# A change to a kernel

A Trainium2 kernel in raw Bass. Each change is traced through the code before it is run; then its result is given, and at the end why.

## The inputs

From the reference program:

~~~python
kernel_name = 'mk_cond_resid_d1_seqx_r2_8d1098'
_drawn_inputs = setup_inputs
def setup_inputs(seed: int=0):
    np.random.seed(seed)
    _w = jnp.asarray
    def _rec_inputs():
        import jax
        import jax.numpy as jnp
        _rk = jax.random.key(seed)
        x = -0.0003929 + 0.9999 * jax.random.normal(jax.random.fold_in(_rk, 1), (64, 128, 2048), jnp.float32)
        _lenS = 128 - jax.random.randint(jax.random.fold_in(_rk, 7), (64,), 0, max(1, 128 // 4) + 1, jnp.int32)
        _lenS2 = 128 - jax.random.randint(jax.random.fold_in(_rk, 8), (64,), 0, max(1, 128 // 4) + 1, jnp.int32)
        itok_B_8_3872 = jax.random.randint(jax.random.fold_in(_rk, 11), (64,), 8, 3873, jnp.int32)
        return (x, itok_B_8_3872)
    x, itok_B_8_3872 = _rec_inputs()
    def _L0_cond_setup():
        import math
        import jax, jax.numpy as jnp
        import numpy as np
        H, N, B, L = (128, 64, 16, 2048)
        DT_MIN, DT_MAX = (0.001, 0.1)
        def _get_kernel(log_dt, C, log_A_real, A_imag, length):
            Cc = C[..., 0] + 1j * C[..., 1]
            dt = jnp.exp(log_dt)
            A = -jnp.exp(log_A_real) + 1j * A_imag
            dtA = A * dt[:, None]
            P = dtA[:, :, None] * jnp.arange(length, dtype=jnp.float32)
            Cs = Cc * (jnp.exp(dtA) - 1.0) / A
            K = 2.0 * jnp.einsum('hn,hnl->hl', Cs, jnp.exp(P)).real
            return K
        key = jax.random.key(seed)
        ks = jax.random.split(key, 6)
        u = jax.random.normal(ks[0], (B, H, L), dtype=jnp.float32)
        length = jax.random.randint(ks[1], (B,), 0, L)
        log_dt = jax.random.uniform(ks[2], (H,), dtype=jnp.float32) * (math.log(DT_MAX) - math.log(DT_MIN)) + math.log(DT_MIN)
        C = jax.random.normal(ks[3], (H, N, 2), dtype=jnp.float32)
        log_A_real = jnp.log(0.5 * jnp.ones((H, N), dtype=jnp.float32))
        A_imag = math.pi * jnp.broadcast_to(jnp.arange(N, dtype=jnp.float32), (H, N))
        D = jax.random.normal(ks[4], (H,), dtype=jnp.float32)
        return {'u': u, 'length': length, 'log_dt': log_dt, 'C': C, 'log_A_real': log_A_real, 'A_imag': A_imag, 'D': D}
    _L0_cond_all = _L0_cond_setup()
    _L0_cond_in = {k: v for k, v in _L0_cond_all.items() if k in ('log_dt', 'C', 'log_A_real', 'A_imag', 'D')}
    del _L0_cond_all
    return {'x': x, 'itok_B_8_3872': itok_B_8_3872, 'L0_cond_log_dt': _L0_cond_in['log_dt'], 'L0_cond_C': _L0_cond_in['C'], 'L0_cond_log_A_real': _L0_cond_in['log_A_real'], 'L0_cond_A_imag': _L0_cond_in['A_imag'], 'L0_cond_D': _L0_cond_in['D']}
def setup_inputs(seed=0):
    import zlib
    import numpy as np
    out = dict(_drawn_inputs(seed))
    spreads = {'L0_cond_log_A_real': (-0.6931471824645996, 0.2)}
    factors = {}
    for name, (base, spread) in spreads.items():
        noise = np.random.default_rng([zlib.crc32(name.encode()), seed]).standard_normal(out[name].shape)
        drawn = base * np.exp(spread * noise) if base else spread * noise
        out[name] = jnp.asarray(drawn.astype(out[name].dtype))
    for name, factor in factors.items():
        out[name] = (out[name] * factor).astype(out[name].dtype)
    return out
~~~

## The kernel

This version passes the check below. Parts that the changes do not touch are left out, as marked.

~~~python
import math
from contextlib import ExitStack
import concourse.bass as bass
from concourse import mybir
ALU = mybir.AluOpType
ACT = mybir.ActivationFunctionType
F32 = mybir.dt.float32
F32R = mybir.dt.float32r
I32 = mybir.dt.int32
B, H, L, N = 64, 128, 2048, 64
P = 128
BLK = 128
CHUNK = 2 * BLK
HALF = L // 2
CPH = HALF // CHUNK
NC = 2 * CPH
SQ = 16
SLOTS = 6
GROUPS = H // SLOTS
KROW = 384
PAD = BLK - 1
POWERS = [2 ** k for k in range(11)]
NPOW = len(POWERS)
R_POW = POWERS.index(CHUNK)
A_POW = POWERS.index(SQ)
EVERY = (NC - 1) * B
XSPLIT = 40
BANKS = 6
STEPS = [("Y1", 8), ("Y1", 12), ("bsel", 8), ("bsel", 12), ("Y1", 0), ("Y1", 4),
         ("B1", 8), ("B1", 12), ("B2", 8), ("B2", 12), ("Y2", 0), ("Y2", 4), ("Y2", 8), ("Y2", 12),
         ("bsel", 0), ("bsel", 4), ("X1", 8), ("X2", 8), ("X1", 12), ("X2", 12),
         ("B1", 0), ("B1", 4), ("B2", 0), ("B2", 4), ("K", 0), ("K", 4), ("K", 8), ("K", 12),
         ("X1", 0), ("X2", 0), ("X1", 4), ("X2", 4), ("R", 0), ("R", 4)]
T_BSEL = STEPS.index(("bsel", 4))
T_K = STEPS.index(("K", 0))
T_R = STEPS.index(("R", 0))
T_END = len(STEPS)
WARM_TABLES, WARM_LOOP, WARM_SCAN = 32, 18, 10
BY_VECTOR = [20, 21, 23, 26, 29, 31, 33]
def s4d_kernel(nc, x, length, log_dt, C, log_A_real, A_imag, D, out):
    ctx = ExitStack()
    with ctx:
        def sb(name, shape, dt=F32):
            return ctx.enter_context(nc.sbuf_tensor(name, shape, dt))
        def sem(name):
            return ctx.enter_context(nc.semaphore(name))
        krows = nc.dram_tensor("krows", [H, KROW], F32)
# ... lines 48 to 50 left out
        dall = sb("dall", [P, H])
# ... lines 52 to 58 left out
        lre_flat = sb("lre", [P, NPOW * N])
        NY = sb("NY", [P, SQ, 3, N])
        NR = sb("NR", [P, 3, 4, N])
        ksb = sb("ksb", [P, SQ, P])
        ident = sb("ident", [P, P])
        W1 = sb("W1", [P, 2, H, SQ])
        W2 = sb("W2", [P, 2, H, SQ])
        B1 = sb("B1", [P, H, SQ])
        B2 = sb("B2", [P, H, SQ])
        q1 = sb("q1", [P, NPOW * N])
        q2 = sb("q2", [P, NPOW * N])
        q3 = sb("q3", [P, NPOW * N])
        q4 = sb("q4", [P, NPOW * N])
        RV = sb("RV", [P, H, 8])
        bsel = sb("bsel", [P, H, SQ])
        tick = sb("tick", [P, 2])
        zpad = sb("zpad", [P, PAD])
        mask = sb("mask", [P, HALF], I32)
# ... lines 77 to 93 left out
        traw = [sb(f"traw{i}", [P, CHUNK]) for i in range(2)]
        thi = [sb(f"thi{i}", [P, CHUNK], F32R) for i in range(2)]
        tlo = [sb(f"tlo{i}", [P, CHUNK], F32R) for i in range(2)]
        npn = NPOW * N
        def view(t, a=0):
            return t[:, a:a + npn].rearrange("p (k n) -> p k n", n=N)
        arg = view(q4)
        lre = view(lre_flat[:])
        NB = room[:].rearrange("p s t -> p (s t)").rearrange("p (i c n) -> p i c n", i=SQ, n=N)
        NX = xall[:, 3:SLOTS, :].rearrange("p s t -> p (s t)").rearrange("p (i c n) -> p i c n", i=SQ, n=N)
        w2_flat = W2[:].rearrange("p a h i -> p (a h i)")
        mag, sn, sh = (view(w2_flat, q * npn) for q in range(3))
        ang, lim = view(wide), view(wide, npn)
        whole = wide[:, 2 * npn:3 * npn]
        def bank(name):
            return ctx.enter_context(nc.psum_tensor(name, [P, 512], F32))
        xt = [bank("xt_even"), bank("xt_odd")]
        vb = [bank(f"v{i}") for i in range(2)]
        yb = [[bank(f"y{i}{k}") for k in range(2)] for i in range(2)]
        pro = [vb[0], vb[1], yb[0][0], yb[0][1], yb[1][0], yb[1][1]]
        l1r, norm, g_re, g_im, t1, t2, t3 = (small[:, i, :] for i in range(7))
        ar, ai = ex0[:, 1:1 + N], aim[:]
        s_prm = sem("s_prm")
# ... lines 117 to 119 left out
        s_dve = sem("s_dve")
# ... lines 121 to 128 left out
        s_nb = sem("s_nb")
        s_ny = sem("s_ny")
        s_nx = sem("s_nx")
        s_nxp = sem("s_nxp")
        s_yneg = sem("s_yneg")
        s_xneg = sem("s_xneg")
        s_bdup = sem("s_bdup")
        s_fill = [sem(f"s_fill{b}") for b in range(BANKS)]
        s_free = [sem(f"s_free{b}") for b in range(BANKS)]
        s_rot = sem("s_rot")
        s_kfin = sem("s_kfin")
# ... lines 140 to 164 left out
        s_uod = sem("s_uod")
# ... lines 166 to 172 left out
        s_thi = sem("s_thi")
        s_tlo = sem("s_tlo")
# ... lines 175 to 177 left out
        o_v = out.rearrange("b h (m f t) -> h f b m t", f=2, t=CHUNK)
        def groups(eng, body):
            for j in range(SLOTS):
                body(0, j)
            with eng.Fori(1, GROUPS - 1) as g:
                for j in range(SLOTS):
                    body(g, j)
            for h in range((GROUPS - 1) * SLOTS, H):
                body(h // SLOTS, h % SLOTS)
        def e_bank(j):
            return yb[(j + 1) % 2][1][:, 0:2 * P]
        def on(g, j, d):
            return g + (j + d) // SLOTS, (j + d) % SLOTS
        def chan(g, j):
            return g * SLOTS + j
        def chunks(t):
            return t[:, 0:NC * B].rearrange("p (c b) -> p c b", b=B)
        def exists(g, j, d):
            return not isinstance(g, int) or 0 <= chan(g, j) + d < H
        def half(n):
            return slice(SQ // 2, SQ) if n == 0 else slice(0, SQ // 2)
        def level(eng, link, table, re, im, first, temps, k, lo=0, hi=N):
            m = 2 ** k
            old, new = slice(SQ - m, SQ), slice(SQ - 2 * m, SQ - m)
            c, s = (t[:, first + k, lo:hi].unsqueeze(1).broadcast_to([P, m, hi - lo]) for t in (lre, lim))
            rc, is_, rs, ic = (t[:, 0:(hi - lo) * m].rearrange("p (m n) -> p m n", m=m) for t in temps)
            eng.tensor_tensor(rc, table[:, old, re, lo:hi], c, ALU.mult)
            eng.tensor_tensor(is_, table[:, old, im, lo:hi], s, ALU.mult)
            eng.tensor_tensor(rs, table[:, old, re, lo:hi], s, ALU.mult)
            link(eng.tensor_tensor(ic, table[:, old, im, lo:hi], c, ALU.mult))
            eng.tensor_tensor(table[:, new, re, lo:hi], rc, is_, ALU.subtract)
            return eng.tensor_tensor(table[:, new, im, lo:hi], rs, ic, ALU.add)
        def minus(eng, table, n):
            return eng.tensor_scalar(table[:, half(n), 2, :], table[:, half(n), 0, :], -1.0, None, ALU.mult)
        def filled(eng, t):
            eng.wait_ge(s_fill[t % BANKS], t // BANKS + 1)
        def four(t):
            return pro[t % BANKS][:].rearrange("p (i h) -> p i h", h=H)
        def place(t):
            table, i = STEPS[t]
            if table == "K":
                return ksb[:, i:i + 4, :]
            whole = {"Y1": W1[:, 1], "Y2": W2[:, 1], "X1": W1[:, 0], "X2": W2[:, 0], "B1": B1[:], "B2": B2[:],
                     "bsel": bsel[:], "R": RV[:]}[table]
            return whole[:, :, i:i + 4].rearrange("p h i -> p i h")
        block = ctx.enter_context(nc.Block())
        @block.sync
        def _(sp):
# ... lines 226 to 228 left out
            sp.dma_start(aim[:], A_imag).then_inc(s_ca, 16)
            sp.dma_start(dall[:], D.rearrange("(a h) -> a h", a=1).broadcast_to([P, H])).then_inc(s_len, 16)
            for f in range(2):
                sp.dma_start(ilen[f * B:(f + 1) * B, :], length.rearrange("(b a) -> b a", a=1)).then_inc(s_len, 16)
# ... lines 233 to 241 left out
            def load_t(g, j):
                src = bass.AP(krows.ap().tensor, chan(g, j) * KROW, [[1, P], [1, CHUNK]])
                sp.dma_start(traw[j % 2][:], src).then_inc(s_t[j % 2], 16)
            for j in range(3):
                load_x(0, j)
# ... lines 247 to 256 left out
            def slot(g, j):
                h = chan(g, j)
                if exists(g, j, 3):
                    if exists(g, j, -3):
                        sp.wait_ge(s_out[(j + 3) % SLOTS], 32 * on(g, j, 3)[0])
                    load_x(*on(g, j, 3))
                if exists(g, j, 2):
                    sp.wait_ge(s_intra, h + 1)
                    load_t(*on(g, j, 2))
                if exists(g, j, -1):
                    sp.wait_ge(s_pred, 2 * h)
                    store(*on(g, j, -1))
# ... lines 269 to 277 left out
        def _(pool):
            done = [0]
            def link(ins):
                done[0] += 1
                ins.then_inc(s_gp, 1)
                pool.wait_ge(s_gp, done[0])
# ... lines 284 to 295 left out
            link(pool.tensor_tensor(t2, ai, ai, ALU.mult))
            pool.tensor_tensor(norm, t1, t2, ALU.add).then_inc(s_norm, 1)
            link(pool.tensor_tensor(t3, c_im, ai, ALU.mult))
            link(pool.tensor_tensor(g_re, c_re, ar, ALU.mult))
# ... lines 300 to 306 left out
            pool.memset(NB[:, SQ - 1, 1, :], 1.0)
            link(pool.memset(NB[:, SQ - 1, 2, :], 0.0))
            pool.wait_ge(s_lam, 1)
            room_x = W1[:, 0].rearrange("p h i -> p (h i)")
            temps = [room_x[:, q * SQ // 2 * N:(q + 1) * SQ // 2 * N] for q in range(4)]
            link(level(pool, link, NB, 1, 2, 0, temps, 0))
            link(level(pool, link, NB, 1, 2, 0, temps, 1))
            level(pool, link, NB, 1, 2, 0, temps, 2).then_inc(s_nb, 1)
            pool.wait_ge(s_nb, 1)
            level(pool, link, NB, 1, 2, 0, temps, 3).then_inc(s_nb, 1)
            pool.wait_ge(s_nx, 1)
            part = SQ // 2 * (N - XSPLIT)
            temps = [wide[:, a:a + part] for a in (0, part, 2 * npn, 2 * npn + part)]
            level(pool, link, NX, 0, 1, A_POW, temps, 3, XSPLIT, N).then_inc(s_nxp, 1)
            for t in range(T_R - BANKS, T_R):
                pool.wait_ge(s_free[t % BANKS], t // BANKS + 1)
            def f_low(g, j):
                pool.wait_ge(s_fhi, chan(g, j) + 1)
                if exists(g, j, -2):
                    pool.wait_ge(s_y, 2 * chan(g, j) - 2)
                pool.tensor_tensor(flo[j % 2][:], pf[j % 2][:, 1, ::-1], fhi[j % 2][:].bitcast(F32),
                                   ALU.subtract).then_inc(s_flo, 1)
            def t_low(g, j):
                pool.wait_ge(s_thi, chan(g, j) + 1)
                pool.tensor_tensor(tlo[j % 2][:], traw[j % 2][:, ::-1], thi[j % 2][:].bitcast(F32),
                                   ALU.subtract).then_inc(s_tlo, 1)
            def channel(g, j):
                h, k = chan(g, j), j % 2
                w1 = W1[:, :, h].unsqueeze(3).broadcast_to([P, 2, SQ, SQ])
                w2 = W2[:, :, h].unsqueeze(3).broadcast_to([P, 2, SQ, SQ])
                b1 = B1[:, h].unsqueeze(1).unsqueeze(1).broadcast_to([P, 2, SQ, SQ])
                b2 = B2[:, h].unsqueeze(1).unsqueeze(1).broadcast_to([P, 2, SQ, SQ])
                if exists(g, j, -1):
                    pool.wait_ge(s_pf, h)
                pool.tensor_tensor(tw1[:], w1, b1, ALU.mult).then_inc(s_gpa, 1)
                pool.tensor_tensor(tw2[:], w2, b2, ALU.mult).then_inc(s_gpa, 1)
                if exists(g, j, -2):
                    f_low(*on(g, j, -2))
                    pool.wait_ge(s_et, h - 1)
                    pool.wait_ge(s_flo, h - 1)
                pool.wait_ge(s_gpa, 2 * h + 2)
                pool.tensor_tensor(pf[k][:], tw1[:].rearrange("p a b c -> p a (b c)"),
                                   tw2[:].rearrange("p a b c -> p a (b c)"), ALU.subtract).then_inc(s_pf, 1)
                if exists(g, j, -2):
                    t_low(*on(g, j, -2))
            groups(pool, channel)
            for h in (H - 2, H - 1):
# ... lines 354 to 356 left out
        def _(act):
            def copy(dst, src):
                return act.activation(dst, src, ACT.Copy)
            def x_high(g, j):
                act.wait_ge(s_tr, 2 * chan(g, j) + 1)
                copy(uhi[j % 3][:], xt[0][:]).then_inc(s_uhi, 1)
            def x_odd(g, j):
                act.wait_ge(s_tr, 2 * chan(g, j) + 2)
                copy(uod[j % 3][:], xt[1][:]).then_inc(s_uod, 1)
            act.wait_ge(s_arg, 1)
            for k in range(1, len(POWERS[::2])):
                act.activation(arg[:, k, :], arg[:, 0, :], ACT.Copy, scale=float(POWERS[2 * k])).then_inc(s_arg, 1)
            x_high(0, 0)
            x_odd(0, 0)
            act.wait_ge(s_ang, 1)
            flat = ang.rearrange("p k n -> p (k n)")
            act.activation(sn.rearrange("p k n -> p (k n)"), flat, ACT.Sin)
            act.activation(sh.rearrange("p k n -> p (k n)"), flat, ACT.Sin, scale=0.5).then_inc(s_sin, 1)
            act.wait_ge(s_lam, 1)
            copy(NX[:, SQ - 1, 0, :], lre[:, 0, :])
            copy(NX[:, SQ - 1, 1, :], lim[:, 0, :]).then_inc(s_xini, 1)
            def outer(n):
                act.wait_ge(s_nb, n + 1)
                copy(NB[:, half(n), 0, :], NB[:, half(n), 1, :]).then_inc(s_bdup, 1)
                copy(NB[:, half(n), 3, :], NB[:, half(n), 2, :]).then_inc(s_bdup, 1)
            def take(first, last):
                for t in range(first, last + 1):
                    if t not in BY_VECTOR:
                        filled(act, t)
                        copy(place(t), four(t)).then_inc(s_free[t % BANKS], 1)
            take(0, 1)
            outer(0)
            take(2, 3)
            act.wait_ge(s_lam, 2)
            copy(NR[:, :, 0, :], lre[:, R_POW:, :]).then_inc(s_rot, 1)
            copy(NR[:, :, 1, :], lre[:, R_POW:, :]).then_inc(s_rot, 1)
            act.activation(NR[:, :, 2, :], lim[:, R_POW:, :], ACT.Copy, scale=-1.0).then_inc(s_rot, 1)
            copy(NR[:, :, 3, :], lim[:, R_POW:, :]).then_inc(s_rot, 1)
            take(4, 13)
            outer(1)
            take(14, T_END - 1)
            def e_high(g, j):
                act.wait_ge(s_et, chan(g, j) + 1)
                copy(ehi[j % 2][:], e_bank(j)[:, 0:P]).then_inc(s_ehi, 1)
            def e_odd(g, j):
                copy(eod[j % 2][:], e_bank(j)[:, P:2 * P]).then_inc(s_eod, 1)
            def f_high(g, j):
                act.wait_ge(s_pf, chan(g, j) + 1)
                if exists(g, j, -2):
                    act.wait_ge(s_y, 2 * chan(g, j) - 2)
                copy(fhi[j % 2][:], pf[j % 2][:, 1, ::-1]).then_inc(s_fhi, 1)
            def t_high(g, j):
                act.wait_ge(s_t[j % 2], 16 * (chan(g, 0) // 2 + j // 2 + 1))
                copy(thi[j % 2][:], traw[j % 2][:, ::-1]).then_inc(s_thi, 1)
            def turned_halves(dst, src):
                copy(dst[0:N], src[N:P])
                return copy(dst[N:P], src[0:N])
            def turn_odds(g, j):
                act.wait_ge(s_in, chan(g, j) + 1)
                turned_halves(turned[j % 2][:, 0:3], chunks(vb[j % 2])[:, 1:6:2]).then_inc(s_turn1, 1)
            def turn_pairs(g, j):
                act.wait_ge(s_pairs, chan(g, j) + 1)
                turned_halves(turned[j % 2][:, 3:5], chunks(vb[j % 2])[:, 2:5:2]).then_inc(s_turn2, 1)
            def turn_evens(g, j):
                act.wait_ge(s_evens, chan(g, j) + 1)
                turned_halves(turned[j % 2][:, 0:3], chunks(vb[j % 2])[:, 2:7:2]).then_inc(s_turn4, 1)
            def z_high(g, j):
                act.wait_ge(s_states, chan(g, j) + 1)
                copy(zhi[j % 2][:, B:], vb[j % 2][:, B:NC * B]).then_inc(s_zhi, 1)
            def slot(g, j):
                here, one, two = (g, j), on(g, j, 1), on(g, j, 2)
                has0, has1, has2 = exists(g, j, 0), exists(g, j, 1), exists(g, j, 2)
                if has0:
                    turn_evens(*here)
                if has1:
                    f_high(*one)
                    turn_odds(*one)
                    t_high(*one)
                if has0:
                    z_high(*here)
                if has2:
                    x_high(*two)
                    e_high(*two)
                    e_odd(*two)
                if has1:
                    turn_pairs(*one)
                if has2:
                    x_odd(*two)
            e_high(0, 0)
            e_odd(0, 0)
            slot(-1, SLOTS - 1)
            groups(act, slot)
        @block.vector
        def _(dve):
            done = [0]
            def link(ins):
                done[0] += 1
                ins.then_inc(s_dve, 1)
                dve.wait_ge(s_dve, done[0])
            def less(dst, src, high):
                return dve.tensor_tensor(dst, src, high.bitcast(F32), ALU.subtract)
            def x_low(g, j):
                dve.wait_ge(s_uhi, chan(g, j) + 1)
                less(ulo[j % 3][:], xt[0][:], uhi[j % 3][:]).then_inc(s_ulo, 1)
            LOG2E = 1.0 / math.log(2.0)
            LN2A = 0.693359375
            LN2B = math.log(2.0) - LN2A
            ROUND = 1.5 * 2.0 ** 23
            def reduced(step, k, r, src):
                if step == 0:
                    return dve.tensor_scalar(r, src, -87.0, 87.0, ALU.max, ALU.min)
# ... lines 468 to 473 left out
            def series(q, k, r, two_k):
                dve.tensor_scalar(two_k.bitcast(I32), k, 127.0, float(2 ** 23), ALU.add, ALU.mult)
                link(dve.tensor_scalar(q, r, 1.0 / math.factorial(7), None, ALU.mult))
                for d in range(6, 0, -1):
                    link(dve.scalar_tensor_tensor(out=q, in0=q, scalar=1.0 / math.factorial(d), in1=r,
                                                  op0=ALU.add, op1=ALU.mult))
            def times_two_k(dst, q, two_k):
                return dve.scalar_tensor_tensor(out=dst, in0=q, scalar=1.0, in1=two_k, op0=ALU.add, op1=ALU.mult)
            def combine(lo, hi):
                m, s, f, re, im, t = (v[:, lo:hi, :] for v in (mag, sh, sn, lre, lim, view(q1)))
                link(dve.scalar_tensor_tensor(out=t, in0=s, scalar=-2.0, in1=s, op0=ALU.mult, op1=ALU.mult))
                dve.tensor_tensor(im, m, f, ALU.mult)
                link(dve.tensor_tensor(t, m, t, ALU.mult))
                dve.tensor_tensor(re, m, t, ALU.add).then_inc(s_lam, 1)
# ... lines 488 to 512 left out
            def take_turns(ins):
                done[0] += 1
                ins.then_inc(s_dve, 1)
                dve.wait_ge(s_dve, done[0] - 1)
# ... lines 517 to 522 left out
                take_turns(reduced(step, k, r, src))
            link(dve.tensor_scalar(flat, flat, 3.1415925, -3.1415925, ALU.min, ALU.max))
            dve.engine_nop().then_inc(s_ang, 1)
            series(q, k, r, k)
            dve.wait_ge(s_norm, 1)
            dve.reciprocal(norm, norm)
            link(times_two_k(mag[:, 0:NPOW:2, :], q.rearrange("p (k n) -> p k n", n=N),
# ... lines 530 to 544 left out
            link(dve.tensor_tensor(l1r, l1r, g_im, ALU.mult))
            dve.tensor_tensor(NY[:, SQ - 1, 1, :], t2, t1, ALU.add)
            link(dve.tensor_tensor(NY[:, SQ - 1, 0, :], t3, l1r, ALU.subtract))
            temps = [q1, q2, q3, q4]
            link(level(dve, link, NY, 1, 0, A_POW, temps, 0))
            link(level(dve, link, NY, 1, 0, A_POW, temps, 1))
            level(dve, link, NY, 1, 0, A_POW, temps, 2).then_inc(s_ny, 1)
            dve.wait_ge(s_ny, 1)
            minus(dve, NY, 0).then_inc(s_yneg, 1)
            level(dve, link, NY, 1, 0, A_POW, temps, 3).then_inc(s_ny, 1)
            dve.wait_ge(s_ny, 2)
            minus(dve, NY, 1).then_inc(s_yneg, 1)
            combine(R_POW, NPOW)
            dve.wait_ge(s_xini, 1)
            link(level(dve, link, NX, 0, 1, A_POW, temps, 0))
            link(level(dve, link, NX, 0, 1, A_POW, temps, 1))
            level(dve, link, NX, 0, 1, A_POW, temps, 2).then_inc(s_nx, 1)
            dve.wait_ge(s_nx, 1)
            minus(dve, NX, 0).then_inc(s_xneg, 1)
            level(dve, link, NX, 0, 1, A_POW, temps, 3, 0, XSPLIT).then_inc(s_nx, 1)
            dve.wait_ge(s_nx, 2)
            dve.wait_ge(s_nxp, 1)
            minus(dve, NX, 1).then_inc(s_xneg, 1)
            dve.wait_ge(s_len, 48)
            dve.wait_ge(s_pool0, 1)
            dve.tensor_copy(flen[:], ilen[:])
            link(dve.tensor_reduce(dsel[:], ident[:, SQ - 1:P:SQ], mybir.AxisListType.X, ALU.add))
            link(dve.tensor_scalar(dall[:], dall[:], 1.0, dsel[:, 0:1], ALU.add, ALU.mult))
            def take(t):
                filled(dve, t)
                dve.tensor_copy(place(t), four(t)).then_inc(s_free[t % BANKS], 1)
            k0 = ksb[:].rearrange("p g (c i) -> p g c i", i=SQ)[:, :, :, SQ - 1]
            for t in BY_VECTOR:
                take(t)
                if t == T_K + 2:
                    for k in range(T_K, T_K + 4):
                        dve.wait_ge(s_free[k % BANKS], k // BANKS + 1)
                    dve.tensor_tensor(k0, k0, dall[:].rearrange("p (g c) -> p g c", c=8),
                                      ALU.add).then_inc(s_kfin, 1)
            x_low(0, 0)
            for k in range(2):
                dve.memset(zhi[k][:, 0:B].bitcast(F32), 0.0)
                dve.memset(zlo[k][:, 0:B].bitcast(F32), 0.0)
            link(dve.tensor_scalar(mask[:], mask[:], flen[:, 0:1], None, ALU.is_lt))
            def e_low(g, j):
                dve.wait_ge(s_eod, chan(g, j) + 1)
                less(elo[j % 2][:], e_bank(j)[:, 0:P], ehi[j % 2][:]).then_inc(s_elo, 1)
            def choose(g, j, part):
                a = part * 512
                dve.memset(tick[:, part:part + 1], 0.0)
                dve.copy_predicated(xs[j][:, a:a + 512], mask[:, a:a + 512], yb[j % 2][part][:]).then_inc(s_pred, 1)
            def times(out, src, h, k, other):
                return dve.scalar_tensor_tensor(out=out, in0=src, scalar=RV[:, h, k:k + 1], in1=other,
                                                op0=ALU.mult, op1=ALU.add)
            def pairs(g, j):
                h, z, m, w = chan(g, j), chunks(vb[j % 2]), mid[j % 2], turned[j % 2]
                dve.wait_ge(s_turn1, h + 1)
                times(m[:], w[:, 0:3], h, 1, z[:, 2:7:2]).then_inc(s_mid1, 1)
                dve.wait_ge(s_mid1, h + 1)
                times(z[:, 2:7:2], z[:, 1:6:2], h, 0, m[:]).then_inc(s_pairs, 1)
# ... lines 605 to 620 left out
            def z_low(g, j):
                dve.wait_ge(s_zhi, chan(g, j) + 1)
                less(zlo[j % 2][:, B:], vb[j % 2][:, B:NC * B], zhi[j % 2][:, B:]).then_inc(s_zlo, 1)
            def slot(g, j):
                h = chan(g, j)
                here, one, two, back = (g, j), on(g, j, 1), on(g, j, 2), on(g, j, -1)
                has0, has1, has2, hasb = exists(g, j, 0), exists(g, j, 1), exists(g, j, 2), exists(g, j, -1)
                if hasb:
                    dve.wait_ge(s_y, 2 * h - 1)
                    choose(*back, 0)
                    dve.wait_ge(s_y, 2 * h)
                    choose(*back, 1)
                if has0:
                    odds(*here)
                if has1:
                    pairs(*one)
                if has0:
                    z_low(*here)
                if has2:
                    x_low(*two)
                    e_low(*two)
                if has1:
                    fours(*one)
# ... lines 644 to 652 left out
        def _(pe):
            pe.wait_ge(s_pool0, 1)
            def keep_warm(n, bank):
                for _ in range(n):
                    pe.transpose(bank[:, 0:P], ident[:], ident[:])
            def turn_x(g, j, par):
                pe.wait_ge(s_x[j], 32 * (g + 1))
                if exists(g, j, -1):
                    pe.wait_ge(s_uod if par else s_ulo, chan(g, j))
                for c in range(CPH):
                    b = 2 * c + par
                    mm = pe.transpose(xt[par][:, c * P:(c + 1) * P], xs[j][:, b * BLK:(b + 1) * BLK], ident[:])
                mm.then_inc(s_tr, 1)
            def turn_e(g, j):
                pe.wait_ge(s_pf, chan(g, j) + 1)
                if exists(g, j, -3):
                    pe.wait_ge(s_pred, 2 * chan(g, j) - 4)
                pe.transpose(e_bank(j)[:, 0:P], pf[j % 2][:, 0, 0:P], ident[:])
                pe.transpose(e_bank(j)[:, P:2 * P], pf[j % 2][:, 0, P:2 * P], ident[:]).then_inc(s_et, 1)
            def three(o, a_hi, a_lo, b_hi, b_lo, start, stop):
                pe.matmul(o, a_hi, b_hi, start=start, stop=False, skip_group_check=True)
                pe.matmul(o, a_hi, b_lo, start=False, stop=False, skip_group_check=True)
                return pe.matmul(o, a_lo, b_hi, start=False, stop=stop, skip_group_check=True)
            def chunk_sums(g, j):
# ... lines 677 to 685 left out
                pe.wait_ge(s_eod, h + 1)
                pe.wait_ge(s_uod, h + 1)
                pe.matmul(v, eod[k][:], uod[j % 3][:, cols], start=False, stop=True,
                          skip_group_check=True).then_inc(s_in, 1)
            def y_cols(g, j, c):
                return yb[j % 2][c // 2][:, (c % 2) * CHUNK:(c % 2 + 1) * CHUNK]
            def toep_even(g, j, c):
                k, b = j % 2, slice(c * P, (c + 1) * P)
                if c == 0:
                    pe.wait_ge(s_tlo, chan(g, j) + 1)
                    if exists(g, j, -2):
                        pe.wait_ge(s_pred, 2 * chan(g, j) - 2)
                three(y_cols(g, j, c), uhi[j % 3][:, b], ulo[j % 3][:, b], thi[k][:], tlo[k][:], c % 2 == 0, False)
            def toep_odd(g, j, c):
                k, b = j % 2, slice(c * P, (c + 1) * P)
                mm = pe.matmul(y_cols(g, j, c)[:, BLK:2 * BLK], uod[j % 3][:, b], traw[k][:, :BLK - 1:-1], start=False,
                               stop=False, skip_group_check=True)
                if c == CPH - 1:
                    mm.then_inc(s_intra, 1)
# ... lines 705 to 712 left out
            def slot(g, j):
                here, one, two = (g, j), on(g, j, 1), on(g, j, 2)
                has0, has1, has2 = exists(g, j, 0), exists(g, j, 1), exists(g, j, 2)
                if has1:
                    chunk_sums(*one)
                if has2:
                    turn_x(*two, 0)
                    turn_x(*two, 1)
                if has0:
                    for c in range(2):
                        toep_even(*here, c)
                        toep_odd(*here, c)
                if has2:
                    turn_e(*two)
                if has0:
                    for c in range(2, CPH):
                        toep_even(*here, c)
                        toep_odd(*here, c)
                    for c in range(CPH):
                        from_state(*here, c)
            natural = {"Y1": (NY, 1), "Y2": (NY, 0), "X1": (NX, 0), "X2": (NX, 1), "B1": (NB, 0), "B2": (NB, 2),
                       "bsel": (NB, 1)}
            def turn(first, last):
                for t in range(first, last + 1):
                    name, i = STEPS[t]
                    if t >= BANKS:
                        pe.wait_ge(s_free[t % BANKS], t // BANKS)
                    for r in range(4):
                        if name == "R":
                            n = min(i + r, 5)
                            src = NR[:, n // 2, 2 * (n % 2):2 * (n % 2) + 2, :]
                        else:
                            table, plane = natural[name]
                            src = table[:, i + r, plane:plane + 2, :]
                        mm = pe.transpose(pro[t % BANKS][:, r * P:(r + 1) * P], src.rearrange("p c n -> p (c n)"),
                                          ident[:])
                    mm.then_inc(s_fill[t % BANKS], 1)
            turn_x(0, 0, 0)
            turn_x(0, 0, 1)
            pe.wait_ge(s_lam, 1)
            keep_warm(WARM_TABLES, pro[BANKS - 1])
            pe.wait_ge(s_yneg, 1)
            turn(0, 1)
            pe.wait_ge(s_nb, 1)
            turn(2, 3)
            pe.wait_ge(s_yneg, 2)
            turn(4, 5)
            pe.wait_ge(s_bdup, 2)
            turn(6, 13)
            pe.wait_ge(s_nb, 2)
            turn(14, 15)
            pe.wait_ge(s_xneg, 1)
            turn(16, 19)
            pe.wait_ge(s_bdup, 4)
            turn(20, 23)
            for t in (T_BSEL - 1, T_BSEL):
                pe.wait_ge(s_free[t % BANKS], t // BANKS + 1)
            for g in range(H // 8):
                t = T_K + g // 4
                if g % 4 == 0:
                    pe.wait_ge(s_free[t % BANKS], t // BANKS)
                mm = pe.matmul(pro[t % BANKS][:, (g % 4) * P:(g % 4 + 1) * P],
                               W1[:, 1, 8 * g:8 * g + 8, :].rearrange("p c i -> p (c i)"),
                               bsel[:, 8 * g:8 * g + 8, :].rearrange("p c i -> p (c i)"), start=True, stop=True)
                if g % 4 == 3:
                    mm.then_inc(s_fill[t % BANKS], 1)
            pe.wait_ge(s_xneg, 2)
            turn(T_K + 4, T_R - 1)
            pe.wait_ge(s_rot, 4)
            turn(T_R, T_END - 1)
            for t in range(T_END - BANKS, T_END):
                pe.wait_ge(s_free[t % BANKS], t // BANKS + 1)
            keep_warm(WARM_LOOP, vb[1])
            turn_e(0, 0)
            slot(-1, SLOTS - 1)
            groups(pe, slot)
_INS = ['x', 'itok_B_8_3872', 'L0_cond_log_dt', 'L0_cond_C', 'L0_cond_log_A_real', 'L0_cond_A_imag', 'L0_cond_D']
def kernel(**inputs):
# ... lines 791 to 796 left out
    for name in _INS:
        a = _np.ascontiguousarray(inputs[name])
        arrays[f"in_{name}_dram"] = a
        args.append(nc.dram_tensor(f"in_{name}_dram", a.shape, _mybir.dt.from_np(a.dtype), kind="ExternalInput").ap())
    out = nc.dram_tensor("out_0_dram", inputs["x"].shape, _mybir.dt.float32, kind="ExternalOutput").ap()
# ... lines 802 to 805 left out
~~~

## The check

Each version is built for the chip and then run in the instruction-level simulator with its race detector on. The run must end, and the outputs must be finite and agree with the reference within bounds. A version can fail by a data race, a semaphore race, a deadlock, NaN or inf, wrong values, a read of memory that it has not written, or a refusal by the build. The simulator fills memory that was never written with NaN and refuses most reads of bytes that still belong to an earlier tile.

## Change 1, to the kernel above

~~~diff
--- before.py
+++ after.py
@@ -25,18 +25,19 @@
 A_POW = POWERS.index(SQ)
 EVERY = (NC - 1) * B
 XSPLIT = 40
-BANKS = 6
-STEPS = [("Y1", 8), ("Y1", 12), ("bsel", 8), ("bsel", 12), ("Y1", 0), ("Y1", 4),
-         ("B1", 8), ("B1", 12), ("B2", 8), ("B2", 12), ("Y2", 0), ("Y2", 4), ("Y2", 8), ("Y2", 12),
-         ("bsel", 0), ("bsel", 4), ("X1", 8), ("X2", 8), ("X1", 12), ("X2", 12),
-         ("B1", 0), ("B1", 4), ("B2", 0), ("B2", 4), ("K", 0), ("K", 4), ("K", 8), ("K", 12),
-         ("X1", 0), ("X2", 0), ("X1", 4), ("X2", 4), ("R", 0), ("R", 4)]
-T_BSEL = STEPS.index(("bsel", 4))
+BANKS = 5
+STEPS = [("bsel", 8), ("bsel", 12), ("Yk", 8), ("Yk", 12), ("Y2", 8), ("Y2", 12), ("Y1", 8), ("Y1", 12),
+         ("Yk", 0), ("Yk", 4), ("bsel", 0), ("bsel", 4), ("Y1", 0), ("Y1", 4), ("Y2", 0), ("Y2", 4),
+         ("K", 0), ("K", 4), ("K", 8), ("K", 12),
+         ("B1", 8), ("B1", 12), ("B2", 8), ("B2", 12), ("B1", 0), ("B1", 4), ("B2", 0), ("B2", 4),
+         ("X1", 8), ("X1", 12), ("X2", 8), ("X2", 12), ("X1", 0), ("X1", 4), ("X2", 0), ("X2", 4), ("R", 0), ("R", 4)]
+FOR_K = [t for t, (name, _) in enumerate(STEPS) if name in ("bsel", "Yk")]
 T_K = STEPS.index(("K", 0))
 T_R = STEPS.index(("R", 0))
 T_END = len(STEPS)
-WARM_TABLES, WARM_LOOP, WARM_SCAN = 32, 18, 10
-BY_VECTOR = [20, 21, 23, 26, 29, 31, 33]
+WARM_TABLES, WARM_LOOP = 32, 18
+BY_VECTOR = [STEPS.index(k) for k in [("B2", 4), ("X1", 12), ("X2", 12), ("X1", 4),
+                                          ("X2", 4), ("R", 0), ("R", 4)]]
 def s4d_kernel(nc, x, length, log_dt, C, log_A_real, A_imag, D, out):
     ctx = ExitStack()
     with ctx:
@@ -61,16 +62,17 @@
         NR = sb("NR", [P, 3, 4, N])
         ksb = sb("ksb", [P, SQ, P])
         ident = sb("ident", [P, P])
-        W1 = sb("W1", [P, 2, H, SQ])
-        W2 = sb("W2", [P, 2, H, SQ])
-        B1 = sb("B1", [P, H, SQ])
-        B2 = sb("B2", [P, H, SQ])
+        W1 = sb("W1", [P, 2, SQ, H])
+        W2 = sb("W2", [P, 2, SQ, H])
+        B1 = sb("B1", [P, SQ, H])
+        B2 = sb("B2", [P, SQ, H])
+        Yk = sb("Yk", [P, H, SQ])
         q1 = sb("q1", [P, NPOW * N])
         q2 = sb("q2", [P, NPOW * N])
         q3 = sb("q3", [P, NPOW * N])
         q4 = sb("q4", [P, NPOW * N])
-        RV = sb("RV", [P, H, 8])
-        bsel = sb("bsel", [P, H, SQ])
+        RV = sb("RV", [P, 8, H])
+        bsel = sb("bsel", [P, SQ, H])
         tick = sb("tick", [P, 2])
         zpad = sb("zpad", [P, PAD])
         mask = sb("mask", [P, HALF], I32)
@@ -101,7 +103,7 @@
         lre = view(lre_flat[:])
         NB = room[:].rearrange("p s t -> p (s t)").rearrange("p (i c n) -> p i c n", i=SQ, n=N)
         NX = xall[:, 3:SLOTS, :].rearrange("p s t -> p (s t)").rearrange("p (i c n) -> p i c n", i=SQ, n=N)
-        w2_flat = W2[:].rearrange("p a h i -> p (a h i)")
+        w2_flat = W2[:].rearrange("p a i h -> p (a i h)")
         mag, sn, sh = (view(w2_flat, q * npn) for q in range(3))
         ang, lim = view(wide), view(wide, npn)
         whole = wide[:, 2 * npn:3 * npn]
@@ -110,7 +112,8 @@
         xt = [bank("xt_even"), bank("xt_odd")]
         vb = [bank(f"v{i}") for i in range(2)]
         yb = [[bank(f"y{i}{k}") for k in range(2)] for i in range(2)]
-        pro = [vb[0], vb[1], yb[0][0], yb[0][1], yb[1][0], yb[1][1]]
+        pro = [vb[0], vb[1], yb[0][0], yb[0][1], yb[1][0]]
+        turns = yb[1][1][:, 0:2 * 4 * N].rearrange("p (c k n) -> p c k n", c=2, n=N)
         l1r, norm, g_re, g_im, t1, t2, t3 = (small[:, i, :] for i in range(7))
         ar, ai = ex0[:, 1:1 + N], aim[:]
         s_prm = sem("s_prm")
@@ -130,6 +133,8 @@
         s_ny = sem("s_ny")
         s_nx = sem("s_nx")
         s_nxp = sem("s_nxp")
+        s_turns = sem("s_turns")
+        s_tlo0 = sem("s_tlo0")
         s_yneg = sem("s_yneg")
         s_xneg = sem("s_xneg")
         s_bdup = sem("s_bdup")
@@ -196,10 +201,10 @@
             return not isinstance(g, int) or 0 <= chan(g, j) + d < H
         def half(n):
             return slice(SQ // 2, SQ) if n == 0 else slice(0, SQ // 2)
-        def level(eng, link, table, re, im, first, temps, k, lo=0, hi=N):
+        def level(eng, link, table, re, im, turn, temps, k, lo=0, hi=N):
             m = 2 ** k
             old, new = slice(SQ - m, SQ), slice(SQ - 2 * m, SQ - m)
-            c, s = (t[:, first + k, lo:hi].unsqueeze(1).broadcast_to([P, m, hi - lo]) for t in (lre, lim))
+            c, s = (t[:, lo:hi].unsqueeze(1).broadcast_to([P, m, hi - lo]) for t in turn)
             rc, is_, rs, ic = (t[:, 0:(hi - lo) * m].rearrange("p (m n) -> p m n", m=m) for t in temps)
             eng.tensor_tensor(rc, table[:, old, re, lo:hi], c, ALU.mult)
             eng.tensor_tensor(is_, table[:, old, im, lo:hi], s, ALU.mult)
@@ -217,9 +222,11 @@
             table, i = STEPS[t]
             if table == "K":
                 return ksb[:, i:i + 4, :]
+            if table == "Yk":
+                return Yk[:, :, i:i + 4].rearrange("p h i -> p i h")
             whole = {"Y1": W1[:, 1], "Y2": W2[:, 1], "X1": W1[:, 0], "X2": W2[:, 0], "B1": B1[:], "B2": B2[:],
                      "bsel": bsel[:], "R": RV[:]}[table]
-            return whole[:, :, i:i + 4].rearrange("p h i -> p i h")
+            return whole[:, i:i + 4, :]
         block = ctx.enter_context(nc.Block())
         @block.sync
         def _(sp):
@@ -307,17 +314,23 @@
             pool.memset(NB[:, SQ - 1, 1, :], 1.0)
             link(pool.memset(NB[:, SQ - 1, 2, :], 0.0))
             pool.wait_ge(s_lam, 1)
-            room_x = W1[:, 0].rearrange("p h i -> p (h i)")
+            room_x = W1[:, 0].rearrange("p i h -> p (i h)")
             temps = [room_x[:, q * SQ // 2 * N:(q + 1) * SQ // 2 * N] for q in range(4)]
-            link(level(pool, link, NB, 1, 2, 0, temps, 0))
-            link(level(pool, link, NB, 1, 2, 0, temps, 1))
-            level(pool, link, NB, 1, 2, 0, temps, 2).then_inc(s_nb, 1)
+            fine = [(lre[:, k], lim[:, k]) for k in range(4)]
+            link(level(pool, link, NB, 1, 2, fine[0], temps, 0))
+            link(level(pool, link, NB, 1, 2, fine[1], temps, 1))
+            level(pool, link, NB, 1, 2, fine[2], temps, 2).then_inc(s_nb, 1)
             pool.wait_ge(s_nb, 1)
-            level(pool, link, NB, 1, 2, 0, temps, 3).then_inc(s_nb, 1)
+            level(pool, link, NB, 1, 2, fine[3], temps, 3).then_inc(s_nb, 1)
+            pool.wait_ge(s_nb, 2)
+            for n in range(2):
+                pool.tensor_copy(NB[:, half(n), 0, :], NB[:, half(n), 1, :]).then_inc(s_bdup, 1)
+                pool.tensor_copy(NB[:, half(n), 3, :], NB[:, half(n), 2, :]).then_inc(s_bdup, 1)
             pool.wait_ge(s_nx, 1)
             part = SQ // 2 * (N - XSPLIT)
             temps = [wide[:, a:a + part] for a in (0, part, 2 * npn, 2 * npn + part)]
-            level(pool, link, NX, 0, 1, A_POW, temps, 3, XSPLIT, N).then_inc(s_nxp, 1)
+            level(pool, link, NX, 0, 1, (lre[:, A_POW + 3], lim[:, A_POW + 3]), temps, 3, XSPLIT,
+                  N).then_inc(s_nxp, 1)
             for t in range(T_R - BANKS, T_R):
                 pool.wait_ge(s_free[t % BANKS], t // BANKS + 1)
             def f_low(g, j):
@@ -332,10 +345,10 @@
                                    ALU.subtract).then_inc(s_tlo, 1)
             def channel(g, j):
                 h, k = chan(g, j), j % 2
-                w1 = W1[:, :, h].unsqueeze(3).broadcast_to([P, 2, SQ, SQ])
-                w2 = W2[:, :, h].unsqueeze(3).broadcast_to([P, 2, SQ, SQ])
-                b1 = B1[:, h].unsqueeze(1).unsqueeze(1).broadcast_to([P, 2, SQ, SQ])
-                b2 = B2[:, h].unsqueeze(1).unsqueeze(1).broadcast_to([P, 2, SQ, SQ])
+                w1 = W1[:, :, :, h].unsqueeze(3).broadcast_to([P, 2, SQ, SQ])
+                w2 = W2[:, :, :, h].unsqueeze(3).broadcast_to([P, 2, SQ, SQ])
+                b1 = B1[:, :, h].unsqueeze(1).unsqueeze(1).broadcast_to([P, 2, SQ, SQ])
+                b2 = B2[:, :, h].unsqueeze(1).unsqueeze(1).broadcast_to([P, 2, SQ, SQ])
                 if exists(g, j, -1):
                     pool.wait_ge(s_pf, h)
                 pool.tensor_tensor(tw1[:], w1, b1, ALU.mult).then_inc(s_gpa, 1)
@@ -347,7 +360,7 @@
                 pool.wait_ge(s_gpa, 2 * h + 2)
                 pool.tensor_tensor(pf[k][:], tw1[:].rearrange("p a b c -> p a (b c)"),
                                    tw2[:].rearrange("p a b c -> p a (b c)"), ALU.subtract).then_inc(s_pf, 1)
-                if exists(g, j, -2):
+                if exists(g, j, -2) and exists(g, j, -3):
                     t_low(*on(g, j, -2))
             groups(pool, channel)
             for h in (H - 2, H - 1):
@@ -373,28 +386,21 @@
             act.activation(sn.rearrange("p k n -> p (k n)"), flat, ACT.Sin)
             act.activation(sh.rearrange("p k n -> p (k n)"), flat, ACT.Sin, scale=0.5).then_inc(s_sin, 1)
             act.wait_ge(s_lam, 1)
+            copy(turns[:, 0], lre[:, A_POW:A_POW + 4, :])
+            copy(turns[:, 1], lim[:, A_POW:A_POW + 4, :]).then_inc(s_turns, 1)
             copy(NX[:, SQ - 1, 0, :], lre[:, 0, :])
             copy(NX[:, SQ - 1, 1, :], lim[:, 0, :]).then_inc(s_xini, 1)
-            def outer(n):
-                act.wait_ge(s_nb, n + 1)
-                copy(NB[:, half(n), 0, :], NB[:, half(n), 1, :]).then_inc(s_bdup, 1)
-                copy(NB[:, half(n), 3, :], NB[:, half(n), 2, :]).then_inc(s_bdup, 1)
             def take(first, last):
                 for t in range(first, last + 1):
                     if t not in BY_VECTOR:
                         filled(act, t)
                         copy(place(t), four(t)).then_inc(s_free[t % BANKS], 1)
-            take(0, 1)
-            outer(0)
-            take(2, 3)
+            take(0, T_R - 1)
             act.wait_ge(s_lam, 2)
             copy(NR[:, :, 0, :], lre[:, R_POW:, :]).then_inc(s_rot, 1)
             copy(NR[:, :, 1, :], lre[:, R_POW:, :]).then_inc(s_rot, 1)
             act.activation(NR[:, :, 2, :], lim[:, R_POW:, :], ACT.Copy, scale=-1.0).then_inc(s_rot, 1)
             copy(NR[:, :, 3, :], lim[:, R_POW:, :]).then_inc(s_rot, 1)
-            take(4, 13)
-            outer(1)
-            take(14, T_END - 1)
             def e_high(g, j):
                 act.wait_ge(s_et, chan(g, j) + 1)
                 copy(ehi[j % 2][:], e_bank(j)[:, 0:P]).then_inc(s_ehi, 1)
@@ -431,7 +437,8 @@
                 if has1:
                     f_high(*one)
                     turn_odds(*one)
-                    t_high(*one)
+                    if has0:
+                        t_high(*one)
                 if has0:
                     z_high(*here)
                 if has2:
@@ -442,6 +449,7 @@
                     turn_pairs(*one)
                 if has2:
                     x_odd(*two)
+            t_high(0, 0)
             e_high(0, 0)
             e_odd(0, 0)
             slot(-1, SLOTS - 1)
@@ -523,6 +531,7 @@
                 take_turns(reduced(step, k, r, src))
             link(dve.tensor_scalar(flat, flat, 3.1415925, -3.1415925, ALU.min, ALU.max))
             dve.engine_nop().then_inc(s_ang, 1)
+            x_low(0, 0)
             series(q, k, r, k)
             dve.wait_ge(s_norm, 1)
             dve.reciprocal(norm, norm)
@@ -545,23 +554,25 @@
             link(dve.tensor_tensor(l1r, l1r, g_im, ALU.mult))
             dve.tensor_tensor(NY[:, SQ - 1, 1, :], t2, t1, ALU.add)
             link(dve.tensor_tensor(NY[:, SQ - 1, 0, :], t3, l1r, ALU.subtract))
-            temps = [q1, q2, q3, q4]
-            link(level(dve, link, NY, 1, 0, A_POW, temps, 0))
-            link(level(dve, link, NY, 1, 0, A_POW, temps, 1))
-            level(dve, link, NY, 1, 0, A_POW, temps, 2).then_inc(s_ny, 1)
+            dve.wait_ge(s_turns, 1)
+            dve.wait_ge(s_uod, 1)
+            temps = [xt[0], q2, xt[1], q4]
+            coarse = [(turns[:, 0, k], turns[:, 1, k]) for k in range(4)]
+            link(level(dve, link, NY, 1, 0, coarse[0], temps, 0))
+            link(level(dve, link, NY, 1, 0, coarse[1], temps, 1))
+            level(dve, link, NY, 1, 0, coarse[2], temps, 2).then_inc(s_ny, 1)
             dve.wait_ge(s_ny, 1)
             minus(dve, NY, 0).then_inc(s_yneg, 1)
-            level(dve, link, NY, 1, 0, A_POW, temps, 3).then_inc(s_ny, 1)
+            level(dve, link, NY, 1, 0, coarse[3], temps, 3).then_inc(s_ny, 1)
             dve.wait_ge(s_ny, 2)
             minus(dve, NY, 1).then_inc(s_yneg, 1)
-            combine(R_POW, NPOW)
             dve.wait_ge(s_xini, 1)
-            link(level(dve, link, NX, 0, 1, A_POW, temps, 0))
-            link(level(dve, link, NX, 0, 1, A_POW, temps, 1))
-            level(dve, link, NX, 0, 1, A_POW, temps, 2).then_inc(s_nx, 1)
+            link(level(dve, link, NX, 0, 1, coarse[0], temps, 0))
+            link(level(dve, link, NX, 0, 1, coarse[1], temps, 1))
+            level(dve, link, NX, 0, 1, coarse[2], temps, 2).then_inc(s_nx, 1)
             dve.wait_ge(s_nx, 1)
             minus(dve, NX, 0).then_inc(s_xneg, 1)
-            level(dve, link, NX, 0, 1, A_POW, temps, 3, 0, XSPLIT).then_inc(s_nx, 1)
+            level(dve, link, NX, 0, 1, coarse[3], temps, 3, 0, XSPLIT).then_inc(s_nx, 1)
             dve.wait_ge(s_nx, 2)
             dve.wait_ge(s_nxp, 1)
             minus(dve, NX, 1).then_inc(s_xneg, 1)
@@ -570,21 +581,19 @@
             dve.tensor_copy(flen[:], ilen[:])
             link(dve.tensor_reduce(dsel[:], ident[:, SQ - 1:P:SQ], mybir.AxisListType.X, ALU.add))
             link(dve.tensor_scalar(dall[:], dall[:], 1.0, dsel[:, 0:1], ALU.add, ALU.mult))
-            def take(t):
+            k0 = ksb[:].rearrange("p g (c i) -> p g c i", i=SQ)[:, :, :, SQ - 1]
+            for t in range(T_K, T_K + 4):
+                dve.wait_ge(s_free[t % BANKS], t // BANKS + 1)
+            dve.tensor_tensor(k0, k0, dall[:].rearrange("p (g c) -> p g c", c=8), ALU.add).then_inc(s_kfin, 1)
+            combine(R_POW, NPOW)
+            for t in BY_VECTOR:
                 filled(dve, t)
                 dve.tensor_copy(place(t), four(t)).then_inc(s_free[t % BANKS], 1)
-            k0 = ksb[:].rearrange("p g (c i) -> p g c i", i=SQ)[:, :, :, SQ - 1]
-            for t in BY_VECTOR:
-                take(t)
-                if t == T_K + 2:
-                    for k in range(T_K, T_K + 4):
-                        dve.wait_ge(s_free[k % BANKS], k // BANKS + 1)
-                    dve.tensor_tensor(k0, k0, dall[:].rearrange("p (g c) -> p g c", c=8),
-                                      ALU.add).then_inc(s_kfin, 1)
-            x_low(0, 0)
             for k in range(2):
                 dve.memset(zhi[k][:, 0:B].bitcast(F32), 0.0)
                 dve.memset(zlo[k][:, 0:B].bitcast(F32), 0.0)
+            dve.wait_ge(s_thi, 1)
+            less(tlo[0][:], traw[0][:, ::-1], thi[0][:]).then_inc(s_tlo0, 1)
             link(dve.tensor_scalar(mask[:], mask[:], flen[:, 0:1], None, ALU.is_lt))
             def e_low(g, j):
                 dve.wait_ge(s_eod, chan(g, j) + 1)
@@ -594,7 +603,7 @@
                 dve.memset(tick[:, part:part + 1], 0.0)
                 dve.copy_predicated(xs[j][:, a:a + 512], mask[:, a:a + 512], yb[j % 2][part][:]).then_inc(s_pred, 1)
             def times(out, src, h, k, other):
-                return dve.scalar_tensor_tensor(out=out, in0=src, scalar=RV[:, h, k:k + 1], in1=other,
+                return dve.scalar_tensor_tensor(out=out, in0=src, scalar=RV[:, k:k + 1, h], in1=other,
                                                 op0=ALU.mult, op1=ALU.add)
             def pairs(g, j):
                 h, z, m, w = chan(g, j), chunks(vb[j % 2]), mid[j % 2], turned[j % 2]
@@ -692,7 +701,10 @@
             def toep_even(g, j, c):
                 k, b = j % 2, slice(c * P, (c + 1) * P)
                 if c == 0:
-                    pe.wait_ge(s_tlo, chan(g, j) + 1)
+                    if exists(g, j, -1):
+                        pe.wait_ge(s_tlo, chan(g, j))
+                    else:
+                        pe.wait_ge(s_tlo0, 1)
                     if exists(g, j, -2):
                         pe.wait_ge(s_pred, 2 * chan(g, j) - 2)
                 three(y_cols(g, j, c), uhi[j % 3][:, b], ulo[j % 3][:, b], thi[k][:], tlo[k][:], c % 2 == 0, False)
@@ -718,7 +730,7 @@
                 if has2:
                     turn_x(*two, 0)
                     turn_x(*two, 1)
-                if has0:
+                if has0 and exists(g, j, -1):
                     for c in range(2):
                         toep_even(*here, c)
                         toep_odd(*here, c)
@@ -730,8 +742,8 @@
                         toep_odd(*here, c)
                     for c in range(CPH):
                         from_state(*here, c)
-            natural = {"Y1": (NY, 1), "Y2": (NY, 0), "X1": (NX, 0), "X2": (NX, 1), "B1": (NB, 0), "B2": (NB, 2),
-                       "bsel": (NB, 1)}
+            natural = {"Y1": (NY, 1), "Yk": (NY, 1), "Y2": (NY, 0), "X1": (NX, 0), "X2": (NX, 1), "B1": (NB, 0),
+                       "B2": (NB, 2), "bsel": (NB, 1)}
             def turn(first, last):
                 for t in range(first, last + 1):
                     name, i = STEPS[t]
@@ -751,38 +763,41 @@
             turn_x(0, 0, 1)
             pe.wait_ge(s_lam, 1)
             keep_warm(WARM_TABLES, pro[BANKS - 1])
+            pe.wait_ge(s_nb, 1)
+            turn(0, 1)
             pe.wait_ge(s_yneg, 1)
-            turn(0, 1)
-            pe.wait_ge(s_nb, 1)
-            turn(2, 3)
+            turn(2, 7)
             pe.wait_ge(s_yneg, 2)
-            turn(4, 5)
-            pe.wait_ge(s_bdup, 2)
-            turn(6, 13)
+            turn(8, 9)
             pe.wait_ge(s_nb, 2)
-            turn(14, 15)
-            pe.wait_ge(s_xneg, 1)
-            turn(16, 19)
-            pe.wait_ge(s_bdup, 4)
-            turn(20, 23)
-            for t in (T_BSEL - 1, T_BSEL):
+            turn(10, 15)
+            for t in FOR_K:
                 pe.wait_ge(s_free[t % BANKS], t // BANKS + 1)
             for g in range(H // 8):
                 t = T_K + g // 4
                 if g % 4 == 0:
                     pe.wait_ge(s_free[t % BANKS], t // BANKS)
                 mm = pe.matmul(pro[t % BANKS][:, (g % 4) * P:(g % 4 + 1) * P],
-                               W1[:, 1, 8 * g:8 * g + 8, :].rearrange("p c i -> p (c i)"),
-                               bsel[:, 8 * g:8 * g + 8, :].rearrange("p c i -> p (c i)"), start=True, stop=True)
+                               Yk[:, 8 * g:8 * g + 8, :].rearrange("p c i -> p (c i)"),
+                               bsel[:, :, 8 * g:8 * g + 8].rearrange("p i c -> p c i"), start=True, stop=True)
                 if g % 4 == 3:
                     mm.then_inc(s_fill[t % BANKS], 1)
+            pe.wait_ge(s_bdup, 2)
+            turn(T_K + 4, T_K + 7)
+            pe.wait_ge(s_bdup, 4)
+            turn(T_K + 8, T_K + 11)
+            pe.wait_ge(s_xneg, 1)
+            turn(T_K + 12, T_K + 15)
             pe.wait_ge(s_xneg, 2)
-            turn(T_K + 4, T_R - 1)
+            turn(T_K + 16, T_R - 1)
             pe.wait_ge(s_rot, 4)
             turn(T_R, T_END - 1)
             for t in range(T_END - BANKS, T_END):
                 pe.wait_ge(s_free[t % BANKS], t // BANKS + 1)
             keep_warm(WARM_LOOP, vb[1])
+            for c in range(2):
+                toep_even(0, 0, c)
+                toep_odd(0, 0, c)
             turn_e(0, 0)
             slot(-1, SLOTS - 1)
             groups(pe, slot)
~~~

### Trace

1. Contents of the diff, in its order.
- `BANKS` goes 6 to 5 and `STEPS` is reordered to 38 entries. `T_K` = 16, `T_R` = 36, `FOR_K` = 0-3, 8-11. `BY_VECTOR` = 27, 29, 31, 33, 35, 36, 37.
- `W1`, `W2`, `B1`, `B2`, `RV`, `bsel` become i-major; `Yk` is new. `w2_flat` is rearranged.
- `pro` loses `yb[1][1]`, which becomes `turns`. `s_turns` and `s_tlo0` are new.
- `level` takes its factors as a pair; `place` changes.
- Pool: `fine`, its own `NB` copies, no `t_low` for channel 0.
- ACT: writes `turns`, loses `outer`, does `take(0, T_R - 1)` before `s_lam` 2, and runs `t_high(0,0)` early.
- DVE: earlier `x_low(0,0)`, temps in `xt`, `combine(R_POW, NPOW)` after the `k0` add, new `tlo[0]`.
- PE: new turn order, K from `Yk`, channel 0 Toeplitz before the loop.

2. `turns` has 2·4·64 = 512 fp32 columns, exactly one 2 KiB bank. ACT writes it from `lre` and `lim` rows 4..7 after `s_lam` 1, and DVE waits `s_turns` 1. Rows 4..7 lie below `R_POW` = 8. The next writer is `turn_e(0,0)` through `e_bank(0)` = `yb[1][1]`. It follows the last `s_free` waits, steps 33, 35, 36 and 37 of which DVE itself increments after its `NX` levels. The bank is handed over in order.

3. Are the `xt` temps legal? `rc` in `xt[0]` pairs with `is_` in `q2`, and `rs` in `xt[1]` with `ic` in `q4`. Each product reads one table from SBUF and one factor from PSUM. The Trainium skill's PSUM page allows a VectorE instruction one PSUM tensor input, and none has two. The largest level is 8·64 = 512 columns. ACT's reads end at `s_uhi` 1 (waited in `x_low`) and `s_uod` 1 (waited). PE's `turn_x(0,1,...)` needs only `s_ulo` 1, which is now early, but in PE's program it stands behind the final `s_free` waits. Closed by `for t in range(T_END - BANKS, T_END)`.

4. Bank rotation: step 5 waits `s_free[0]` 1 (step 0), step 16 waits `s_free[1]` 3 (step 11), step 37 waits `s_free[2]` 7 (step 32). ACT takes 0-26, 28, 30, 32, 34; DVE takes the other seven. Step 32 reuses bank 2 and needs step 27, a DVE take. DVE gets there after `s_free` of 16-19, which ACT supplies without DVE. R fills need `s_rot` 4, after ACT's step 34; that needs step 29, again DVE. No cycle appears.

5. Pool's `NB`: levels end at `s_nb` 2, then the copies raise `s_bdup` to 4. PE waits 2 before steps 20-23 and 4 before 24-27. `room_x` is `W1[:, 0]`, all 2048 columns; its first new occupant is X1 at step 28, behind `s_bdup` 4. Ordered.

6. Channel 0: `t_high(0,0)` raises `s_thi` 1, DVE makes `tlo[0]` and raises `s_tlo0`, and PE waits for it. `ulo[0]` was written by the earlier `x_low`, with many `link` waits in between; `uhi[0]` was waited for by that same `x_low`, and `uod[0]` through `s_uod` 1. Channel 1 needs `s_tlo` 1, the first Pool `t_low`, so the counts agree. `toep_odd` at c = 3 in `slot(0,0)` still gives `s_intra` 1.

7. Layout: `W1[:, :, :, h]` is [P, 2, 16], `B1[:, :, h]` is [P, 16], `RV[:, k:k + 1, h]` is [P, 1]. The K matmul reads `Yk` as contiguous 128 and `bsel` as (c, i), 8 by 16, steps 1 and 128. Both give the same (c, i) order. `Yk` adds 8 KiB per partition; the whole SBUF sum cannot be formed with lines 48-58 and 77-93 left out.

8. What did the moved waits protect in `W2`? `mag, sn, sh = (view(w2_flat, q * npn) for q in range(3))` with npn = 704 puts `mag` at 0..704, `sn` at 704..1408 and `sh` at 1408..2112. `combine(8, 11)` reads `mag` 512..704, `sn` 1216..1408 and `sh` 1920..2112. In the old code ACT waited `s_lam` 2 before `take(4, 13)`, so every Y2 and X2 write to `W2` by ACT came after that combine. DVE's own takes followed it too. Now `take(0, T_R - 1)` precedes `act.wait_ge(s_lam, 2)`.

9. First overlap: step 14, ("Y2", 0), is written by ACT to `W2[:, 1, 0:4, :]`, columns 2048..2560. The last row of `sh`, k = 10, is 2048..2112. DVE reaches combine only after `s_free` of steps 16-19, all taken by ACT after 14. ScalarE is a strict FIFO by the Trainium skill's TensorE page, so the overwrite comes first on every schedule. This is an ordered overwrite, not a race: `lre` and `lim` at power 1024 come from Y2 data, and `NR` and then `RV` carry them.

10. Second overlap: step 30, ("X2", 8), is ACT's, since 30 is not in `BY_VECTOR`. It writes `W2[:, 0, 8:12, :]`, columns 1024..1536, across all of `sn` 1216..1408 that combine reads in `dve.tensor_tensor(im, m, f, ALU.mult)`. Could anything hold step 30 behind combine? Its fill needs PE past `s_bdup` 4 (Pool) and `s_xneg` 1 (DVE, raised before combine), plus bank 0 free at 6, steps 0, 5, ..., 25, all ACT's. PE's steps 28 and 29 need 23 and 24, also ACT's. The first PE wait on a DVE take is at step 32. ACT itself waits only for fills. `s_kfin` and `s_lam` 2 are not waited for on this path, so nothing puts the combine read before the write.

11. Could the reverse order exist? Combine waits `s_free` for 16-19 only, the highest being bank 4 at 4 (step 19). That says nothing of step 30. The DVE read of `sn` and the ACT write are unordered both ways. The other ACT X2 write, step 34, lies behind PE's step 32 and DVE's take of 27, so it is ordered.

12. Weighing: the write of step 14 damages values on every schedule, but it shows only when outputs are compared. The `sn` pair of step 10 has no semaphore path in either direction on any schedule, and a race detector meets it in the prologue, before any output exists. The forecast is a data race on `W2` between DVE's late combine and ACT's X2 take, with wrong values behind it.

Verdict before the run: it fails with a data race (chance of passing: 4 in 100).

### Result

The version failed with a data race.

~~~text
RaceCondition: Single-core race (core 0)
WRITE(W2) without proper synchronization with prior op READ(W2) which is DVE instruction #122, but this WRITE is only synchronized with DVE instructions through #109.
Prior Instruction I-1682 : DVE TensorTensor wait:S[s_dve]>=56 out=[dt.float32@wide_set+1216:[[2112, 128], [1, 192]]] in=[dt.float32@W2_set+512:[[4096, 128], [1, 192]], dt.float32@W2_set+1216:[[4096, 128], [1, 192]]] op=AluOpType.mult 
Current Instruction I-917 : ACT Activation wait:S[s_fill0]>=7 out=[dt.float32@W2_set+1024:[[4096, 128], [1, 512]]] in=[dt.float32@v0_set:[[512, 128], [1, 512]], 0, 1, 0] func=ActivationFunctionType.Copy  update:S[s_free0]++1
~~~

## Trying a fix

Steps 10 and 11 found it: DVE's `wide_set+1216` product reads `W2_set+1216`, and ACT's `s_fill0` 7 copy, step 30, writes `W2_set+1024`. ACT needs `s_lam` 2 before step 14; waiting there alone deadlocks, so combine must also precede DVE's K waits.

~~~diff
--- before.py
+++ after.py
@@ -396,6 +396,7 @@
                         filled(act, t)
                         copy(place(t), four(t)).then_inc(s_free[t % BANKS], 1)
-            take(0, T_R - 1)
+            take(0, STEPS.index(("Y2", 0)) - 1)
             act.wait_ge(s_lam, 2)
+            take(STEPS.index(("Y2", 0)), T_R - 1)
             copy(NR[:, :, 0, :], lre[:, R_POW:, :]).then_inc(s_rot, 1)
             copy(NR[:, :, 1, :], lre[:, R_POW:, :]).then_inc(s_rot, 1)
@@ -567,4 +568,5 @@
             dve.wait_ge(s_ny, 2)
             minus(dve, NY, 1).then_inc(s_yneg, 1)
+            combine(R_POW, NPOW)
             dve.wait_ge(s_xini, 1)
             link(level(dve, link, NX, 0, 1, coarse[0], temps, 0))
@@ -586,5 +588,4 @@
                 dve.wait_ge(s_free[t % BANKS], t // BANKS + 1)
             dve.tensor_tensor(k0, k0, dall[:].rearrange("p (g c) -> p g c", c=8), ALU.add).then_inc(s_kfin, 1)
-            combine(R_POW, NPOW)
             for t in BY_VECTOR:
                 filled(dve, t)
~~~

ACT's steps 4 and 5 write `W2` from column 3072 up, clear of `sh`, which ends at 2112; every overlapping write now follows `s_lam` 2. Combine sits after the `NY` levels, which need no ACT take, so the new wait closes no cycle. `q1` is no longer a level temp. The remaining risk is a later fault, in the channel loop or left-out lines, that the race hid; a pass is likely. Chance of passing: 86 in 100.

The patched version passed the check.

The pass confirms both halves together: ACT's split take and DVE's earlier `combine`; neither half ran alone, and the patched version was not run on a chip. The patch cures the fault. It gives up the change's placing of `combine` behind the `k0` add, and ACT's step 14 now waits for `combine`. By the code, `combine` could also stand after the NX levels, ahead of DVE's `s_free` waits for K, with the same ACT wait.

## Why change 1 failed

The rule comes from the code and the message: new results may go into a column range of the `w2_flat` scratch only when a wait or an explicit drain puts the write after the last read of that range. Columns that no later reader needs, such as those of steps 4 and 5, may be written earlier. The original kernel had `act.wait_ge(s_lam, 2)` before `take(4, 13)`, ahead of all Y2 and X2 copies.

A chip would be harmed too: even if DVE beats step 30, step 14 overwrites `sh` before `combine` reads it, so `lre` for power 1024 is wrong (not run).

The trace in hindsight. Steps 10 and 11 decided it: they name the reported pair, the columns of `sn` and of the write, and the missing semaphore path.

Step 9 is partly false: "`lre` and `lim` at power 1024 come from Y2 data". `im` is `m` times `f`, that is `mag` times `sn`. Step 14 touches only `sh`, so of the pair only `lre` takes Y2 data there.

Step 3 is too narrow where it says that `turn_x(0,1,...)` "needs only `s_ulo` 1": both calls also wait for `s_x[1]`, and the odd one waits for `s_uod` 1 in place of `s_ulo`. Its conclusion stands, because it rests on the final `s_free` waits.

That second fault, the ordered overwrite by step 14, stands in the failing version by the code, though the message does not show it. The patched version lacks it, because `("Y2", 0)` now follows `s_lam` 2.

The passing run has the same `BANKS`, `turns`, `xt` temps and layouts, which supports steps 2 to 7 in the simulator. It also settles that SBUF, whose total step 7 left open, holds `Yk`.

To carry over. When a change moves a late reader of scratch that shares a buffer with later results, or moves the wait on its semaphore, list the column range of each reader and of each new occupant. Where the ranges overlap, find the wait or the explicit drain that puts the write after the last read, on one engine too, and check that the reader does not itself wait for those writes.
